# A change to a kernel

A Trainium2 kernel in Tile. Each change is traced through the code before it is run; then its result is given, and at the end why.

## The inputs

From the reference program:

~~~python
kernel_name = 'mk_adj_resnorm_d2_adj_512_022de6'
def setup_inputs(seed: int = 0):
    np.random.seed(seed)
    _w = jnp.asarray
    def _rec_inputs():
        import jax
        import jax.numpy as jnp
        _gk = jax.random.key(seed)
        x = -0.0002928 + 1 * jax.random.normal(jax.random.fold_in(_gk, 1), (32, 512, 512), jnp.float32)
        _w = (1.0 + jnp.arange(512, dtype=jnp.float32)) ** -0.5
        _w = _w / _w.mean()
        _pij = jnp.clip(0.03125 * _w[:, None] * _w[None, :], 0.0, 1.0)
        _a = jax.random.uniform(jax.random.fold_in(_gk, 2), (512, 512)) < _pij
        _a = jnp.logical_or(_a, jnp.eye(512, dtype=bool))
        _af = _a.astype(jnp.float32)
        adj = _af
        return x, adj
    x, adj = _rec_inputs()
    def _L0_gnn_setup():
        import jax, jax.numpy as jnp
        import numpy as np
        B, N, D = (4, 2048, 512)
        H, HD = (8, 64)
        key = jax.random.key(seed)
        ks = jax.random.split(key, 6)
        x = jax.random.normal(ks[0], (B, N, D), dtype=jnp.float32)
        adj = (jax.random.uniform(ks[1], (N, N)) < 0.1).astype(jnp.float32)
        adj = jnp.maximum(adj, jnp.eye(N, dtype=jnp.float32))
        s = 0.02
        Wq = jax.random.normal(ks[2], (D, H * HD), dtype=jnp.float32) * s
        Wk = jax.random.normal(ks[3], (D, H * HD), dtype=jnp.float32) * s
        Wv = jax.random.normal(ks[4], (D, H * HD), dtype=jnp.float32) * s
        bq = jnp.zeros((H * HD,), dtype=jnp.float32)
        bk = jnp.zeros((H * HD,), dtype=jnp.float32)
        bv = jnp.zeros((H * HD,), dtype=jnp.float32)
        return {'x': x, 'adj': adj, 'Wq': Wq, 'bq': bq, 'Wk': Wk, 'bk': bk, 'Wv': Wv, 'bv': bv}
    _L0_gnn_all = _L0_gnn_setup()
    _L0_gnn_in = {k: v for k, v in _L0_gnn_all.items() if k in ('Wq', 'bq', 'Wk', 'bk', 'Wv', 'bv', )}
    del _L0_gnn_all
    def _L1_gnn_setup():
        import jax, jax.numpy as jnp
        import numpy as np
        B, N, F_IN, F_OUT = (16, 2048, 512, 512)
        key = jax.random.key(seed)
        k1, k2, k3 = jax.random.split(key, 3)
        x = jax.random.normal(k1, (B, N, F_IN), dtype=jnp.float32)
        adj = jax.random.uniform(k2, (N, N), dtype=jnp.float32)
        bound = np.sqrt(6.0 / F_OUT)
        weight = jax.random.uniform(k3, (F_IN, F_OUT), dtype=jnp.float32, minval=-bound, maxval=bound)
        bias = jnp.zeros((F_OUT,), dtype=jnp.float32)
        return {'x': x, 'adj': adj, 'weight': weight, 'bias': bias}
    _L1_gnn_all = _L1_gnn_setup()
    _L1_gnn_in = {k: v for k, v in _L1_gnn_all.items() if k in ('weight', 'bias', )}
    del _L1_gnn_all
    return {
        "x": x,
        "adj": adj,
        "L0_gnn_Wq": _L0_gnn_in["Wq"],
        "L0_gnn_bq": _L0_gnn_in["bq"],
        "L0_gnn_Wk": _L0_gnn_in["Wk"],
        "L0_gnn_bk": _L0_gnn_in["bk"],
        "L0_gnn_Wv": _L0_gnn_in["Wv"],
        "L0_gnn_bv": _L0_gnn_in["bv"],
        "L1_gnn_weight": _L1_gnn_in["weight"],
        "L1_gnn_bias": _L1_gnn_in["bias"],
    }
~~~

## The kernel

This version passes the check below.

~~~python
from contextlib import ExitStack
import concourse.bass as bass
import concourse.tile as tile
from concourse import mybir
from concourse.bass import ts
from concourse.masks import make_identity
from concourse._compat import with_exitstack
F32 = mybir.dt.float32
I32 = mybir.dt.int32
U8 = mybir.dt.uint8
F32R = mybir.dt.float32r
AF = mybir.ActivationFunctionType
ALU = mybir.AluOpType
AX = mybir.AxisListType
P = 128
H = 8
HD = 64
EPS = 1e-5
MASKED = -1e9
FAR = 255.0
TINY = 1.1754943508222875e-38
CUT = 60.0
INV_LOW, INV_HIGH = 1e-25, 1e25
DEG_LOW, DEG_HIGH = 1e-12, 1e12
class InOrder:
    def __init__(self, tc, engine):
        self.tc, self.engine = tc, engine
    def __getattr__(self, name):
        op = getattr(self.engine, name)
        def pinned(*args, **kwargs):
            return self.tc.keep_in_program_order(op(*args, **kwargs))
        return pinned
@with_exitstack
def unshifted(
    ctx: ExitStack,
    tc: tile.TileContext,
    x: bass.AP,
    adj: bass.AP,
    Wq: bass.AP,
    bq: bass.AP,
    Wk: bass.AP,
    bk: bass.AP,
    Wv: bass.AP,
    bv: bass.AP,
    W1: bass.AP,
    b1: bass.AP,
    out: bass.AP,
):
    nc = tc.nc
    B, N, D = x.shape
    NT = N // P
    DT = D // P
    G = H // 2
    SCALE = 1.0 / HD**0.5
    tensor, vector, scalar, gpsimd = (InOrder(tc, e) for e in (nc.tensor, nc.vector, nc.scalar, nc.gpsimd))
    consts = ctx.enter_context(tc.tile_pool(name="consts", bufs=1))
    acts = ctx.enter_context(tc.tile_pool(name="acts", bufs=2))
    work = ctx.enter_context(tc.tile_pool(name="work", bufs=2))
    small = ctx.enter_context(tc.tile_pool(name="small", bufs=3))
    ps_mm = ctx.enter_context(tc.tile_pool(name="ps_mm", bufs=3, space=bass.MemoryType.PSUM))
    ps_sc = ctx.enter_context(tc.tile_pool(name="ps_sc", bufs=2, space=bass.MemoryType.PSUM))
    ps_av = ctx.enter_context(tc.tile_pool(name="ps_av", bufs=1, space=bass.MemoryType.PSUM))
    HALF = N // 2
    X = {}
    XT = consts.tile([P, 7, 2, HALF], F32, name="xT")
    def load_x(b, j):
        if b == 0 and j == 1:
            X[b, j] = work.tile([P, 8, DT, 32], F32, name="x1", tag="e", bufs=6)
        else:
            X[b, j] = acts.tile([P, 8, DT, 32], F32, name="x", bufs=1)
        for q in range(4):
            nc.sync.dma_start(
                X[b, j][32 * q : 32 * (q + 1)],
                x[b, ts(j, HALF), ts(q, P)].rearrange("(k s) (t r) -> s k t r", s=32, r=32),
            )
    def turn(b, j):
        vector.transpose(
            XT[:, 2 * j : 2 * j + 2].rearrange("p i u (k s) -> p (i u) k s", s=32),
            X.pop((b, j)).rearrange("p k t r -> p t k r"),
        )
        if j == 0 and b:
            load_x(b, 1)
    def combine(b, at):
        to, a, c = ((4, 2, 0), (5, 3, 4), (6, 3, 2), (2, 5, 1))[at]
        engine = gpsimd if b else vector
        engine.tensor_tensor(XT[:, to], XT[:, a], XT[:, c], ALU.subtract)
    R = {}
    def load_residual(b):
        if b < B - 2:
            t = acts.tile([P, NT, D], F32, name="xr", tag="zT", bufs=1)
            R[b] = [t[:, i, :] for i in range(NT)]
        elif b == B - 2:
            R[b] = [XT[:, i].rearrange("p u o -> p (u o)") for i in range(NT)]
        else:
            t = [acts.tile([P, 2, D], F32, name="xr2", tag="kq", bufs=5) for _ in range(2)]
            R[b] = [t[i // 2][:, i % 2, :] for i in range(NT)]
        for i in range(NT):
            nc.sync.dma_start(R[b][i], x[b, ts(i, P), :])
    def load_parts(w, name, engine):
        t = consts.tile([P, 7, 2, HALF], F32, name=name)
        for i in range(2):
            for q in range(4):
                engine.dma_start(
                    t[32 * q : 32 * (q + 1), 2 * i : 2 * i + 2].rearrange("r j u o -> r (j u) o"),
                    w[ts(q, P), ts(i, HALF)].rearrange("(t r) o -> r t o", r=32),
                )
        return t
    def weigh_part(t, engine, at):
        to, a, c, op = (
            (4, 2, 3, ALU.add), (5, 4, 0, ALU.subtract), (6, 0, 2, ALU.subtract), (2, 1, 5, ALU.subtract)
        )[at]
        engine.tensor_tensor(t[:, to], t[:, a], t[:, c], op)
    def weigh(t, engine):
        for at in range(4):
            weigh_part(t, engine, at)
    def load_row(v, name, engine):
        t = consts.tile([P, v.shape[0]], F32, name=name)
        engine.dma_start(t, bass.AP(tensor=v.tensor, offset=v.offset, ap=[[0, P], [1, v.shape[0]]]))
        return t
    def load_column(v, name):
        t = consts.tile([P, DT], F32, name=name)
        nc.sync.dma_start(t, v.rearrange("(t p) -> p t", p=P))
        return t
    load_x(0, 0)
    load_x(0, 1)
    wv = load_parts(Wv, "wv", nc.scalar)
    bv_r = load_row(bv, "bv_r", nc.scalar)
    bk_c = load_column(bk, "bk_c")
    bq_c = load_column(bq, "bq_c")
    wk = load_parts(Wk, "wk", nc.sync)
    wq = load_parts(Wq, "wq", nc.sync)
    adj_sb = acts.tile([P, NT, N], F32, name="yT")
    nc.sync.dma_start(adj_sb, adj.rearrange("(t p) o -> p t o", p=P))
    w1 = consts.tile([P, 7, 2, HALF], F32, name="w1")
    for i in range(2):
        nc.sync.dma_start(
            w1[:, 2 * i : 2 * i + 2].rearrange("p j u o -> p (j u) o"),
            W1[:, ts(i, HALF)].rearrange("(t p) o -> p t o", p=P),
        )
    b1_r = load_row(b1, "b1_r", nc.sync)
    ident = consts.tile([P, P], F32, name="ident")
    make_identity(nc, ident)
    minus_half = consts.tile([P, NT], F32, name="minus_half")
    gpsimd.memset(minus_half, -0.5)
    half = consts.tile([P, NT], F32, name="half")
    gpsimd.memset(half, 0.5)
    sel = consts.tile([P, 2, 32], F32, name="sel")
    gpsimd.memset(sel, 0.0)
    for c in range(2):
        gpsimd.memset(sel[:, c, c : c + 1], 1.0)
    FINE = consts.tile([P, B], F32, name="fine")
    maskT = consts.tile([P, NT, N], U8, name="maskT")
    adjT = consts.tile([P, NT, N], F32R, name="adjT")
    dis = consts.tile([P, NT], F32, name="dis")
    lost = consts.tile([P, NT], F32, name="lost")
    def adjacency(m):
        p = ps_mm.tile([P, N], F32, name="mm")
        for n in range(NT):
            tensor.transpose(p[:, ts(n, P)], adj_sb[:, n, ts(m, P)], ident)
        vector.tensor_scalar(maskT[:, m, :], p, 0.0, FAR, op0=ALU.is_equal, op1=ALU.mult)
        vector.tensor_copy(adjT[:, m, :], p)
        off = work.tile([P, N], F32, name="off", tag="e", bufs=6)
        vector.tensor_tensor(off, p, adjT[:, m, :], ALU.not_equal)
        vector.tensor_reduce(lost[:, m : m + 1], off, AX.X, ALU.add)
    deg = consts.tile([P, NT], F32, name="deg")
    rdeg = consts.tile([P, NT], F32, name="rdeg")
    eps2 = consts.tile([P, NT], F32, name="eps2")
    plain = consts.tile([P, NT], F32, name="plain")
    def degrees():
        vector.tensor_reduce(deg, adj_sb, AX.X, ALU.add)
        safe = consts.tile([P, NT], F32, name="safe")
        vector.tensor_scalar(safe, deg, DEG_LOW, None, op0=ALU.max)
        gpsimd.tensor_tensor(dis, safe, minus_half, ALU.pow)
        gpsimd.tensor_tensor(rdeg, safe, half, ALU.pow)
        vector.tensor_scalar(eps2, safe, EPS, None, op0=ALU.mult)
        vector.tensor_scalar(plain, deg, DEG_LOW, None, op0=ALU.is_gt)
        vector.scalar_tensor_tensor(plain, deg, DEG_HIGH, plain, op0=ALU.is_lt, op1=ALU.mult)
    KQ, V = {}, {}
    bias = consts.tile([P, 2, DT], F32, name="bias")
    step = consts.tile([P, 2, 2], F32, name="step")
    def biases():
        vector.tensor_copy(bias[:, 0], bk_c)
        vector.tensor_scalar(bias[:, 1], bq_c, SCALE, None, op0=ALU.mult)
        vector.tensor_sub(step, bias[:, :, 2:], bias[:, :, :2])
    def value_biases():
        vector.tensor_sub(bv_r[:, HALF:], bv_r[:, HALF:], bv_r[:, :HALF])
    def seven(multiply, first, middle, out):
        t = {}
        def piece(k, i, j):
            p = ps_mm.tile([P, 2, HALF], F32, name="mm")
            multiply(p, i, j)
            if k == 0:
                t["e1"] = work.tile([P, 2, HALF], F32, name="e1", bufs=1)
                first(t["e1"], p)
            elif k == 1:
                vector.tensor_add(out(0, 0), t["e1"], p)
            elif k == 2:
                t["u1"] = t["e1"]
                vector.tensor_add(t["u1"], t["e1"], p)
            elif k == 3:
                t["u2"] = work.tile([P, 2, HALF], F32, name="u2", bufs=1)
                middle(t["u2"], t["u1"], p)
            elif k == 4:
                vector.tensor_add(out(1, 1), t["u2"], p)
                vector.tensor_add(t["u1"], t["u1"], p)
            elif k == 5:
                vector.tensor_sub(out(1, 0), t["u2"], p)
            elif k == 6:
                vector.tensor_add(out(0, 1), t["u1"], p)
        order = [(0, 0), (1, 1), (5, 5), (6, 6), (4, 4), (3, 2), (2, 3)]
        return [(2.1, piece, (k, *args)) for k, args in enumerate(order)]
    def values_of(b):
        def multiply(p, i, j):
            for r in range(2):
                for u in range(2):
                    tensor.matmul(
                        p[:, r, :], XT[:, j, u, ts(r, P)], wv[:, i, u, :],
                        start=u == 0, stop=u == 1,
                    )
        def first(e1, p):
            V[b] = acts.tile([P, NT, D], F32, name="v")
            vector.tensor_add(e1, p, bv_r[:, None, :HALF].to_broadcast([P, 2, HALF]))
        def middle(u2, u1, p):
            vector.tensor_add(u2, u1, p)
            vector.tensor_add(u2, u2, bv_r[:, None, HALF:].to_broadcast([P, 2, HALF]))
        def out(i, j):
            return V[b][:, 2 * j : 2 * j + 2, ts(i, HALF)]
        return seven(multiply, first, middle, out)
    def keys_and_queries(b, r):
        def multiply(p, i, j):
            for c, w in enumerate((wk, wq)):
                for u in range(2):
                    tensor.matmul(
                        p[:, c, :], w[:, i, u, ts(r, P)], XT[:, j, u, :],
                        start=u == 0, stop=u == 1,
                    )
        def first(e1, p):
            for g in (r, r + 2):
                KQ[b, g] = acts.tile([P, 2, N], F32, name="kq", bufs=5)
            for c in range(2):
                scalar.activation(e1[:, c], p[:, c], AF.Identity, bias=bias[:, c, r : r + 1], scale=1.0)
        def middle(u2, u1, p):
            for c in range(2):
                vector.scalar_tensor_tensor(
                    u2[:, c], u1[:, c], step[:, c, r : r + 1], p[:, c], op0=ALU.add, op1=ALU.add
                )
        def out(i, j):
            return KQ[b, r + 2 * i][:, :, ts(j, HALF)]
        return seven(multiply, first, middle, out)
    def turns(b):
        return [(0, turn, (b, 0))], [(0, turn, (b, 1))] + [(0, combine, (b, k)) for k in range(4)]
    E, ACC, AV, SM, YT, HI, LO = {}, {}, {}, {}, {}, {}, {}
    def scores(s):
        b, g, jj = s
        E[s] = [work.tile([P, 2, N], F32, name="e", bufs=6) for _ in range(2)]
        for l in range(2):
            j = 2 * jj + l
            e = E[s][l]
            p = ps_sc.tile([P, 2, N], F32, name="sc")
            for k in range(2):
                r = slice(k * HD, (k + 1) * HD)
                tensor.matmul(p[:, k, :], KQ[b, g][r, 0, ts(j, P)], KQ[b, g][r, 1, :], start=True, stop=True)
            vector.scalar_tensor_tensor(
                e, p, CUT, maskT[:, j, None, :].to_broadcast([P, 2, N]), op0=ALU.min, op1=ALU.subtract
            )
            scalar.activation(e, e, AF.Exp)
    def accumulate(s):
        b, g, jj = s
        n = 2 * ORDER.index(g) + jj
        a = None
        if b == B - 1:
            if n in (2, 6, 7):
                a = XT[:, 0:2] if n == 7 else XT[:, 4:6]
                a = a.rearrange("p k u o -> p k (u o)")
            elif n == 3:
                a = acts.tile([P, 2, N], F32, name="acc3", tag="kq", bufs=5)
        if a is None and (jj == 0 or b == B - 1):
            a = work.tile([P, 2, N], F32, name="acc", bufs=2)
        if a is not None:
            ACC.setdefault((b, g), []).append(a)
            gpsimd.tensor_add(a, E[s][0], E[s][1])
        else:
            for l in range(2):
                gpsimd.tensor_add(ACC[b, g][0], ACC[b, g][0], E[s][l])
    def values(s):
        b, g, jj = s
        e = E.pop(s)
        if jj == 0:
            AV[b, g] = ps_av.tile([P, N], F32, name="av")
        av = AV[b, g]
        for l in range(2):
            j = 2 * jj + l
            for k in range(2):
                tensor.matmul(
                    av[k * HD : (k + 1) * HD, :], V[b][:, j, ts(2 * g + k, HD)], e[l][:, k, :],
                    start=j == 0, stop=j == NT - 1,
                )
        if jj == 0:
            return
        yb = work.tile([P, 4, NT, 32], F32, name="yb", bufs=1)
        vector.transpose(
            yb.rearrange("p l i s -> p i l s"), av.rearrange("p (i r l) -> p i l r", i=NT, l=4)
        )
        if g == ORDER[0]:
            YT[b] = acts.tile([P, NT, D], F32, name="yT")
        for q in range(4):
            nc.sync.dma_start(
                YT[b][:, :, (4 * g + q) * 32 : (4 * g + q + 1) * 32],
                yb[32 * q : 32 * (q + 1)],
            )
    def sums(b, c):
        p = ps_mm.tile([P, N], F32, name="mm")
        for q in range(4):
            parts = ACC[b, ORDER[2 * c + q // 2]]
            for k, a in enumerate(parts):
                tensor.matmul(
                    p[32 * q : 32 * (q + 1), :], sel[:, c, :], a[:, q % 2, :],
                    start=k == 0, stop=k == len(parts) - 1,
                )
        if c == 0:
            SM[b] = work.tile([P, N], F32, name="sT", bufs=1)
            if b < B - 1:
                scalar.copy(SM[b], p)
            else:
                vector.tensor_scalar(SM[b], p, 1e-36, None, op0=ALU.max)
        else:
            vector.scalar_tensor_tensor(SM[b], p, 1e-36, SM[b], op0=ALU.max, op1=ALU.add)
    def statistics(y, mv):
        st = small.tile([P, 6], F32, name="st")
        vector.bn_stats(st, y)
        vector.bn_aggr(mv, st)
    def roots(mv, eps):
        k = mv.shape[1]
        ve = small.tile([P, k], F32, name="ve")
        if eps is None:
            vector.tensor_scalar(ve, mv[:, :, 1], EPS, None, op0=ALU.add)
        else:
            vector.tensor_tensor(ve, mv[:, :, 1], eps, ALU.add)
        low = small.tile([P, k], F32, name="nmu")
        vector.tensor_scalar(low, mv[:, :, 0], -1.0, None, op0=ALU.mult)
        rstd = small.tile([P, k], F32, name="rstd")
        gpsimd.tensor_tensor(rstd, ve, minus_half[:, :k], ALU.pow)
        add = small.tile([P, k], F32, name="add")
        gpsimd.tensor_tensor(add, low, rstd, ALU.mult)
        return rstd, add
    def finish(b):
        t = {}
        def inverse(cs):
            sT = SM[b]
            p = ps_mm.tile([P, NT, 2, 2, 32], F32, name="mm")
            for i in range(NT):
                tensor.transpose(p[:, i].rearrange("p a k r -> p (a k r)"), sT[:, ts(i, P)], ident)
            if cs[0] == 0:
                t["inv"] = small.tile([P, NT, H], F32, name="inv")
            inv = t["inv"].rearrange("p i (a c k) -> p i a c k", a=2, c=2)
            for c in cs:
                vector.reciprocal(inv[:, :, :, c], p[:, :, :, :, c])
        def judge():
            inv = t["inv"].rearrange("p i h -> p (i h)")
            low = small.tile([P, NT * H], F32, name="low")
            vector.tensor_scalar(low, inv, INV_LOW, None, op0=ALU.is_gt)
            vector.scalar_tensor_tensor(low, inv, INV_HIGH, low, op0=ALU.is_lt, op1=ALU.mult)
            vector.tensor_reduce(FINE[:, b : b + 1], low, AX.X, ALU.add)
        def add(i):
            y = YT[b][:, i, :]
            vector.tensor_mul(
                y.rearrange("p (h d) -> p h d", h=H), y.rearrange("p (h d) -> p h d", h=H),
                t["inv"][:, i, :, None].to_broadcast([P, H, HD]),
            )
            gpsimd.tensor_add(y, y, R[b][i])
        def add_half(i, c):
            y = YT[b][:, i, :].rearrange("p (a c k d) -> p a c k d", a=2, c=2, k=2)
            r = R[b][i].rearrange("p (a c q) -> p a c q", a=2, c=2)
            inv = t["inv"][:, i, :].rearrange("p (a c k) -> p a c k", a=2, c=2)
            for a in range(2):
                vector.tensor_mul(
                    y[:, a, c], y[:, a, c], inv[:, a, c, :, None].to_broadcast([P, 2, HD])
                )
            to = y[:, :, c].rearrange("p a k d -> p a (k d)")
            gpsimd.tensor_add(to, to, r[:, :, c])
        def measure(i):
            if i == 0:
                t["mv"] = small.tile([P, NT, 2], F32, name="mv")
            statistics(YT[b][:, i, :], t["mv"][:, i, :])
        def root():
            t["rstd"], t["add"] = roots(t["mv"], None)
        def norm(i):
            if i == 0:
                if b < B - 1:
                    HI[b], LO[b] = (acts.tile([P, NT, D], F32R, name=k, bufs=1) for k in ("hi", "lo"))
                    LO[b] = [LO[b][:, k, :] for k in range(NT)]
                else:
                    HI[b] = acts.tile([P, NT, D], F32R, name="hi2", tag="v")
                    lo = [acts.tile([P, 2, D], F32R, name="lo2", tag="kq", bufs=5) for _ in range(2)]
                    LO[b] = [lo[k // 2][:, k % 2, :] for k in range(NT)]
            x1 = YT[b][:, i, :]
            scalar.activation(
                x1, x1, AF.Identity, bias=t["add"][:, i : i + 1], scale=t["rstd"][:, i : i + 1]
            )
            scalar.activation(HI[b][:, i, :], x1, AF.Copy, scale=dis[:, i : i + 1])
        def split(i):
            x1 = YT[b][:, i, :]
            vector.scalar_tensor_tensor(
                LO[b][i], x1, dis[:, i : i + 1], HI[b][:, i, :], op0=ALU.mult, op1=ALU.subtract
            )
            gpsimd.tensor_add(x1, x1, b1_r)
        def grow(i):
            x1 = YT[b][:, i, :]
            scalar.activation(x1, x1, AF.Copy, scale=rdeg[:, i : i + 1])
        def block(f):
            return [(0, f, (i,)) for i in range(NT)]
        return dict(
            early=[(0.6, inverse, ((0,),))] + [(0, add_half, (i, 0)) for i in range(NT)],
            late=[(0.6, inverse, ((1,),))] + [(0, add_half, (i, 1)) for i in range(NT)],
            inverse=[(0.6, inverse, ((0, 1),))], add=block(add), measure=block(measure), root=[(0, root, ())],
            judge=[(0, judge, ())], norm=block(norm), split=block(split), grow=block(grow),
        )
    def weave(side, main):
        out, done = [], 0
        for k, piece in enumerate(main):
            due = len(side) * (k + 1) // len(main)
            out += side[done:due] + [piece]
            done = due
        return out + side[done:]
    def convolve(b):
        t = {}
        last = b == B - 1
        def first(d):
            p = ps_mm.tile([P, N], F32, name="mm")
            for m in range(NT):
                tensor.matmul(p, HI[b][:, m, ts(d, P)], adjT[:, m, :], start=m == 0, stop=False)
                tensor.matmul(p, LO[b][m][:, ts(d, P)], adjT[:, m, :], start=False, stop=m == NT - 1)
            take(d, p, scalar.copy)
        def block(m):
            if m == 0:
                t["p"] = [ps_sc.tile([P, 2, N], F32, name="sc") for _ in range(2)]
            for d in range(DT):
                p = t["p"][d // 2][:, d % 2]
                tensor.matmul(p, HI[b][:, m, ts(d, P)], adjT[:, m, :], start=m == 0, stop=False)
                tensor.matmul(p, LO[b][m][:, ts(d, P)], adjT[:, m, :], start=False, stop=m == NT - 1)
        def unload(d):
            take(d, t["p"][d // 2][:, d % 2], vector.tensor_copy if d % 2 else scalar.copy)
        def take(d, p, copy):
            if d == 0:
                t["z"] = acts.tile([P, 4, 2, HALF], F32, name="zT", bufs=1)
            i, u = divmod(d, 2)
            z = t["z"].rearrange("p (j i) u n -> p j i u n", i=2)
            copy(z[:, :, i, u], p.rearrange("p (j n) -> p j n", j=2))
        def slot(k):
            return t["z"][:, k] if k < 4 else t["parts"][:, k - 4]
        def combine(at):
            if at == 0:
                t["parts"] = acts.tile([P, 3, 2, HALF], F32, name="parts", tag="hi", bufs=1)
            to, a, c = ((4, 2, 0), (5, 3, 4), (6, 3, 2), (2, 5, 1))[at]
            engine = vector if last and at < 2 else gpsimd
            engine.tensor_tensor(slot(to), slot(a), slot(c), ALU.subtract)
        def of(tile, i, j):
            return tile[:, 2 * j : 2 * j + 2, ts(i, HALF)]
        def second(k, i, j):
            p = ps_mm.tile([P, 2, HALF], F32, name="mm")
            for r in range(2):
                for u in range(2):
                    tensor.matmul(
                        p[:, r, :], slot(j)[:, u, ts(r, P)], w1[:, i, u, :], start=u == 0, stop=u == 1
                    )
            if k == 0:
                tags = dict(tag="lo", bufs=1) if b < B - 3 or b == B - 2 else dict(tag="v")
                t["y"] = acts.tile([P, NT, D], F32, name="y", **tags)
                t["e1"] = work.tile([P, 2, HALF], F32, name="e1", bufs=1)
                scalar.copy(t["e1"], p)
            y = t["y"]
            if k == 0:
                vector.tensor_add(of(y, 0, 0), of(YT[b], 0, 0), p)
            elif k == 1:
                vector.tensor_add(of(y, 0, 0), of(y, 0, 0), p)
            elif k == 2:
                vector.tensor_add(t["e1"], t["e1"], p)
                gpsimd.tensor_add(of(y, 0, 1), of(YT[b], 0, 1), t["e1"])
            elif k == 3:
                t["u2"] = work.tile([P, 2, HALF], F32, name="u2", bufs=1)
                vector.tensor_add(t["u2"], t["e1"], p)
                gpsimd.tensor_add(of(y, 1, 0), of(YT[b], 1, 0), t["u2"])
                gpsimd.tensor_add(of(y, 1, 1), of(YT[b], 1, 1), t["u2"])
            elif k == 4:
                vector.tensor_add(of(y, 0, 1), of(y, 0, 1), p)
            elif k == 5:
                vector.tensor_sub(of(y, 1, 0), of(y, 1, 0), p)
            elif k == 6:
                vector.tensor_add(of(y, 0, 1), of(y, 0, 1), p)
                vector.tensor_add(of(y, 1, 1), of(y, 1, 1), p)
        def measure(n):
            if n == 0:
                t["mv"] = small.tile([P, NT, 2], F32, name="mv2")
            statistics(t["y"][:, n, :], t["mv"][:, n, :])
        def root(n, k):
            t[n] = roots(t["mv"][:, n : n + k], eps2[:, n : n + k])
        def store(n, at):
            y = t["y"][:, n, :]
            rstd, add = (a[:, n - at : n - at + 1] for a in t[at])
            if last and n == NT - 1:
                vector.tensor_scalar(y, y, rstd, add, op0=ALU.mult, op1=ALU.add)
            else:
                scalar.activation(y, y, AF.Identity, bias=add, scale=rstd)
            nc.sync.dma_start(out[b, ts(n, P), :], y)
        order = [(0, 0), (1, 1), (5, 5), (6, 6), (2, 3), (3, 2), (4, 4)]
        return dict(
            first=[(2.1, first, (d,)) for d in range(DT)],
            block=[(2.1, block, (m,)) for m in range(NT)],
            unload=[(0, unload, (d,)) for d in range(DT)],
            parts=[(0, combine, (k,)) for k in range(4)],
            second=[(2.1, second, (k, *args)) for k, args in enumerate(order)],
            measure=[(0, measure, (n,)) for n in range(NT)],
            root=[(0, root, (0, NT))],
            store=[(0, store, (n, 0)) for n in range(NT)],
            roots=[(0, root, (n, 2)) for n in (0, 2)],
            stores=[(0, store, (n, n - n % 2)) for n in range(NT)],
        )
    def run(pieces, share=1.0):
        due = share * sum(c for c, _, _ in pieces)
        done = 0
        while pieces and (done < due or share == 1.0):
            c, f, args = pieces.pop(0)
            f(*args)
            done += c
    ORDER = (0, 2, 1, 3)
    blocks = [(b, g) for b in range(B) for g in ORDER]
    S = len(blocks)
    weigh(wv, gpsimd)
    run(sum(turns(0), []))
    weigh(wk, gpsimd)
    scalar.activation(wq[:, :4], wq[:, :4], AF.Copy, scale=SCALE)
    first = values_of(0)
    run(first[:2])
    value_biases()
    biases()
    if B > 1:
        load_x(1, 0)
    run(first[2:])
    masks = [(0, adjacency, (m,)) for m in range(NT)]
    first = keys_and_queries(0, 0)
    run(first[:1])
    weigh(wq, vector)
    run(first[1:])
    run(weave(masks, keys_and_queries(0, 1)))
    one, two = turns(1)
    run(one)
    side, rest, held = [], [], None
    for k in range(S + 1):
        b, at = divmod(k, G)
        if at == 1:
            run(side)
            if b:
                load_residual(b - 1)
            if b + 2 < B:
                load_x(b + 2, 0)
            if b + 1 < B:
                main, kq = values_of(b + 1) + keys_and_queries(b + 1, 0), keys_and_queries(b + 1, 1)
                turn0, turn1 = turns(b + 2) if b + 2 < B else ([], [])
                main += kq[:5]
            if b == 0:
                w1_parts = [(0, weigh_part, (w1, gpsimd, i)) for i in range(4)]
                side = main[:7] + [(0, degrees, ())] + weave(w1_parts, main[7:]) + turn0 + kq[5:] + turn1
            elif b < B - 1:
                f, c = finish(b - 1), convolve(b - 1)
                norm, split, grow = f["norm"], f["split"], f["grow"]
                add, measure = f["add"], f["measure"]
                beside = {
                    0: rest[:1], 1: rest[1:2], 2: rest[2:3], 4: rest[3:4], 5: rest[4:5] + f["inverse"],
                    6: rest[5:6] + add[:2], 7: rest[6:] + add[2:], 9: measure[:2], 10: measure[2:3],
                    11: measure[3:] + f["root"], 12: f["judge"], 13: norm[:2], 14: norm[2:3] + split[:1],
                    15: norm[3:] + split[1:2], 16: split[2:3], 17: split[3:], 18: turn0,
                }
                side = sum(([piece] + beside.get(i, []) for i, piece in enumerate(main)), [])
                side += c["first"] + c["parts"] + grow + kq[5:] + turn1[:1]
                if b < B - 2:
                    s = c["second"]
                    side += s[:1] + turn1[1:2] + s[1:4] + turn1[2:3] + s[4:5] + turn1[3:4]
                    side += s[5:6] + c["measure"][:1] + turn1[4:] + s[6:] + c["measure"][1:2]
                    rest = c["measure"][2:] + c["root"] + c["store"]
                else:
                    held = c
            else:
                f, c = finish(b - 1), convolve(b - 1)
                s, norm, split = held["second"], f["norm"], f["split"]
                side = s[:1] + f["inverse"] + s[1:2] + f["add"][:2] + s[2:3] + f["add"][2:] + s[3:4] + f["measure"][:2]
                side += s[4:5] + f["measure"][2:] + f["root"] + s[5:6] + f["judge"] + held["measure"][:2] + s[6:]
                spread = norm[:2] + held["measure"][2:3] + split[:1] + norm[2:3] + held["measure"][3:] + split[1:2]
                spread += held["root"] + norm[3:] + split[2:] + held["store"]
                side += [(0.5, *piece[1:]) for piece in spread] + c["first"] + c["parts"] + f["grow"]
        if k < S:
            scores((*blocks[k], 0))
        if k:
            values((*blocks[k - 1], 0))
            values((*blocks[k - 1], 1))
            if k % 2 == 0:
                sums(blocks[k - 1][0], (k - 1) % G // 2)
        if k < S:
            accumulate((*blocks[k], 0))
            scores((*blocks[k], 1))
            accumulate((*blocks[k], 1))
        if k == 0:
            run(two)
        if k == S - 2:
            load_residual(B - 1)
            last = finish(B - 1)
        if k == S - 1:
            run(last["early"])
        run(side, 1.0 / (G - (at - 1) % G))
    f, e = last, convolve(B - 1)
    s, norm, split, block, add = c["second"], f["norm"], f["split"], e["block"], f["late"][1:]
    run(s[:2] + f["late"][:1] + add[:2] + s[2:3] + add[2:] + s[3:4] + f["measure"] + f["root"] + s[4:5])
    run(norm[:2] + s[5:6] + split[:1] + block[:1] + norm[2:3] + split[1:2] + s[6:] + block[1:2])
    run(norm[3:] + split[2:3] + block[2:3] + split[3:] + block[3:] + f["judge"])
    count = small.tile([P, 1], F32, name="count")
    more = small.tile([P, 1], F32, name="more")
    ones = small.tile([P, 1], F32, name="ones")
    bad = small.tile([1, 1], I32, name="bad")
    vector.tensor_reduce(count, FINE, AX.X, ALU.add)
    vector.tensor_reduce(more, lost, AX.X, ALU.add)
    vector.tensor_sub(count, count, more)
    vector.tensor_reduce(more, plain, AX.X, ALU.add)
    vector.tensor_add(count, count, more)
    vector.memset(ones, 1.0)
    run(e["unload"] + e["parts"] + f["grow"])
    s, tail = e["second"], c["measure"] + c["root"] + c["store"]
    run(s[:1] + tail[:1] + s[1:2] + tail[1:2] + s[2:3] + tail[2:3] + s[3:4] + tail[3:5] + s[4:5])
    p = ps_mm.tile([1, 1], F32, name="mm")
    tensor.matmul(p, count, ones, start=True, stop=True)
    vector.tensor_scalar(bad, p, -1.0, float(P * B * NT * H + N), op0=ALU.mult, op1=ALU.add)
    run(s[5:6] + e["measure"][:2] + e["roots"][:1] + tail[5:7] + s[6:] + e["measure"][2:] + e["roots"][1:])
    run(e["stores"][:2] + tail[7:] + e["stores"][2:])
    return nc.values_load(bad, min_val=0, max_val=P * B * NT * H + N * N + N)
@with_exitstack
def general(
    ctx: ExitStack,
    tc: tile.TileContext,
    x: bass.AP,
    adj: bass.AP,
    Wq: bass.AP,
    bq: bass.AP,
    Wk: bass.AP,
    bk: bass.AP,
    Wv: bass.AP,
    bv: bass.AP,
    W1: bass.AP,
    b1: bass.AP,
    out: bass.AP,
):
    nc = tc.nc
    B, N, D = x.shape
    NT = N // P
    DT = D // P
    SCALE = 1.0 / HD**0.5
    consts = ctx.enter_context(tc.tile_pool(name="consts", bufs=1))
    acts = ctx.enter_context(tc.tile_pool(name="acts", bufs=2))
    work = ctx.enter_context(tc.tile_pool(name="work", bufs=3))
    small = ctx.enter_context(tc.tile_pool(name="small", bufs=4))
    ps_mm = ctx.enter_context(tc.tile_pool(name="ps_mm", bufs=2, space=bass.MemoryType.PSUM))
    ps_sc = ctx.enter_context(tc.tile_pool(name="ps_sc", bufs=2, space=bass.MemoryType.PSUM))
    ps_tr = ctx.enter_context(tc.tile_pool(name="ps_tr", bufs=2, space=bass.MemoryType.PSUM))
    ps_av = ctx.enter_context(tc.tile_pool(name="ps_av", bufs=2, space=bass.MemoryType.PSUM))
    X = {}
    def load_x(b):
        X[b] = acts.tile([P, NT, D], F32, name="x")
        nc.sync.dma_start(X[b], x[b].rearrange("(t p) d -> p t d", p=P))
    def load_weight(w, name, pool=consts):
        t = pool.tile([P, DT, w.shape[1]], F32, name=name)
        nc.sync.dma_start(t, w.rearrange("(t p) o -> p t o", p=P))
        return t
    def load_row(v, name):
        t = consts.tile([P, v.shape[0]], F32, name=name)
        nc.sync.dma_start(t, bass.AP(tensor=v.tensor, offset=v.offset, ap=[[0, P], [1, v.shape[0]]]))
        return t
    def load_column(v, name):
        t = consts.tile([P, DT], F32, name=name)
        nc.sync.dma_start(t, v.rearrange("(t p) -> p t", p=P))
        return t
    load_x(0)
    wq = load_weight(Wq, "wq")
    wk = load_weight(Wk, "wk")
    bk_c = load_column(bk, "bk_c")
    bq_c = load_column(bq, "bq_c")
    wv = load_weight(Wv, "wv")
    bv_r = load_row(bv, "bv_r")
    adj_sb = load_weight(adj, "ob", acts)
    w1 = load_weight(W1, "w1")
    b1_r = load_row(b1, "b1_r")
    ident = consts.tile([P, P], F32, name="ident")
    make_identity(nc, ident)
    minus_half = consts.tile([P, NT], F32, name="minus_half")
    nc.gpsimd.memset(minus_half, -0.5)
    bq_s = consts.tile([P, DT], F32, name="bq_s")
    nc.vector.tensor_scalar(bq_s, bq_c, SCALE, None, op0=ALU.mult)
    mask = consts.tile([P, NT, N], F32, name="mask")
    nc.vector.tensor_scalar(mask, adj_sb, 0.0, MASKED, op0=ALU.is_equal, op1=ALU.mult)
    naT = consts.tile([P, NT, N], F32, name="naT")
    def norm_adj():
        deg = consts.tile([P, NT], F32, name="deg")
        nc.vector.tensor_reduce(deg, adj_sb, AX.X, ALU.add)
        pos = consts.tile([P, NT], F32, name="pos")
        nc.vector.tensor_scalar(pos, deg, 0.0, None, op0=ALU.is_gt)
        safe = consts.tile([P, NT], F32, name="safe")
        nc.vector.tensor_scalar(safe, deg, TINY, None, op0=ALU.max)
        root = consts.tile([P, NT], F32, name="root")
        nc.gpsimd.tensor_tensor(root, safe, minus_half, ALU.pow)
        dis = consts.tile([P, NT], F32, name="dis")
        nc.vector.tensor_mul(dis, root, pos)
        for n in range(NT):
            nc.vector.tensor_scalar(adj_sb[:, n, :], adj_sb[:, n, :], dis[:, n : n + 1], None, op0=ALU.mult)
        for m in range(NT):
            p = ps_mm.tile([P, N], F32, name="mm")
            for n in range(NT):
                nc.tensor.transpose(p[:, ts(n, P)], adj_sb[:, n, ts(m, P)], ident)
            nc.vector.tensor_scalar(naT[:, m, :], p, dis[:, m : m + 1], None, op0=ALU.mult)
    QT, KT, V = {}, {}, {}
    def project(b):
        xb = X[b]
        xT = acts.tile([P, DT, N], F32, name="xT", bufs=1)
        for d in range(DT):
            p = ps_mm.tile([P, N], F32, name="mm")
            for n in range(NT):
                nc.tensor.transpose(p[:, ts(n, P)], xb[:, n, ts(d, P)], ident)
            nc.scalar.copy(xT[:, d, :], p)
        QT[b] = acts.tile([P, DT, N], F32, name="qT")
        KT[b] = acts.tile([P, DT, N], F32, name="kT")
        V[b] = acts.tile([P, NT, D], F32, name="v")
        for w, bias, scale, to in ((wk, bk_c, 1.0, KT[b]), (wq, bq_s, SCALE, QT[b])):
            for o in range(DT):
                p = ps_mm.tile([P, N], F32, name="mm")
                for d in range(DT):
                    nc.tensor.matmul(p, w[:, d, ts(o, P)], xT[:, d, :], start=d == 0, stop=d == DT - 1)
                nc.scalar.activation(to[:, o, :], p, AF.Identity, bias=bias[:, o : o + 1], scale=scale)
        for n in range(NT):
            p = ps_mm.tile([P, D], F32, name="mm")
            for d in range(DT):
                nc.tensor.matmul(p, xT[:, d, ts(n, P)], wv[:, d, :], start=d == 0, stop=d == DT - 1)
            nc.vector.tensor_add(V[b][:, n, :], p, bv_r)
    E, ET, SUMS, AV, X1 = {}, {}, {}, {}, {}
    def scores(s):
        b, i, h = s
        r = slice((h % 2) * HD, (h % 2 + 1) * HD)
        p = ps_sc.tile([P, N], F32, name="sc")
        nc.tensor.matmul(p, QT[b][r, h // 2, ts(i, P)], KT[b][r, h // 2, :], start=True, stop=True)
        neg = work.tile([P, N], F32, name="neg")
        low = small.tile([P, 1], F32, name="low")
        nc.vector.tensor_tensor_reduce(
            neg, p, mask[:, i, :], scale=-1.0, scalar=3.4028234663852886e38, op0=ALU.add, op1=ALU.min, accum_out=low
        )
        if h == 0:
            SUMS[b, i] = small.tile([P, H], F32, name="sums")
        E[s] = work.tile([P, N], F32, name="e", bufs=4)
        nc.scalar.activation(
            E[s], neg, AF.Exp, bias=low, scale=-1.0, accum_out=SUMS[b, i][:, h : h + 1]
        )
    def turn(s):
        e = E.pop(s)
        p = ps_tr.tile([P, NT, P], F32, name="tr")
        for j in range(NT):
            nc.tensor.transpose(p[:, j, :], e[:, ts(j, P)], ident)
        ET[s] = work.tile([P, NT, P], F32, name="eT")
        if s[2] % 2:
            nc.vector.tensor_copy(ET[s], p)
        else:
            nc.scalar.copy(ET[s], p)
    def layer_norm(to, y):
        st = small.tile([P, 6], F32, name="st")
        nc.vector.bn_stats(st, y)
        mv = small.tile([P, 2], F32, name="mv")
        nc.vector.bn_aggr(mv, st)
        ve = small.tile([P, 1], F32, name="ve")
        nc.vector.tensor_scalar(ve, mv[:, 1:2], EPS, None, op0=ALU.add)
        rstd = small.tile([P, 1], F32, name="rstd")
        nc.gpsimd.tensor_tensor(rstd, ve, minus_half[:, 0:1], ALU.pow)
        nc.vector.tensor_scalar(to, y, mv[:, 0:1], rstd, op0=ALU.subtract, op1=ALU.mult)
    def values(s):
        b, i, h = s
        if h == 0:
            AV[b, i] = ps_av.tile([P, H, HD], F32, name="av")
        av = AV[b, i]
        et = ET.pop(s)
        for j in range(NT):
            nc.tensor.matmul(
                av[:, h, :], et[:, j, :], V[b][:, j, ts(h, HD)], start=j == 0, stop=j == NT - 1
            )
        if h < H - 1:
            return
        inv = small.tile([P, H], F32, name="inv")
        nc.vector.reciprocal(inv, SUMS.pop((b, i)))
        y = work.tile([P, D], F32, name="y")
        nc.vector.tensor_mul(
            y.rearrange("p (h d) -> p h d", h=H), av, inv[:, :, None].to_broadcast([P, H, HD])
        )
        nc.gpsimd.tensor_add(y, y, X[b][:, i, :])
        if i == 0:
            X1[b] = acts.tile([P, NT, D], F32, name="x1")
        layer_norm(X1[b][:, i, :], y)
    def convolve(b):
        x1 = X1.pop(b)
        zT = acts.tile([P, DT, N], F32, name="zT", bufs=1)
        for d in range(DT):
            p = ps_mm.tile([P, N], F32, name="mm")
            for m in range(NT):
                nc.tensor.matmul(p, x1[:, m, ts(d, P)], naT[:, m, :], start=m == 0, stop=m == NT - 1)
            nc.scalar.copy(zT[:, d, :], p)
        ob = acts.tile([P, NT, D], F32, name="ob")
        for n in range(NT):
            xb1 = work.tile([P, D], F32, name="xb1", bufs=2)
            nc.gpsimd.tensor_add(xb1, x1[:, n, :], b1_r)
            p = ps_mm.tile([P, D], F32, name="mm")
            for d in range(DT):
                nc.tensor.matmul(p, zT[:, d, ts(n, P)], w1[:, d, :], start=d == 0, stop=d == DT - 1)
            y = work.tile([P, D], F32, name="y")
            nc.vector.tensor_add(y, p, xb1)
            layer_norm(ob[:, n, :], y)
        nc.sync.dma_start(out[b].rearrange("(t p) d -> p t d", p=P), ob)
    steps = [(b, i, h) for b in range(B) for i in range(NT) for h in range(H)]
    S = len(steps)
    PER = NT * H
    project(0)
    norm_adj()
    for k in range(S + 3):
        if k < S:
            b, at = divmod(k, PER)
            if at == PER // 2 and b + 1 < B:
                project(b + 1)
            scores(steps[k])
        if 2 <= k < S + 2:
            turn(steps[k - 2])
        if k >= 3:
            values(steps[k - 3])
            b, at = divmod(k - 3, PER)
            if at == 0 and b + 1 < B:
                load_x(b + 1)
            if at == 8 and b:
                convolve(b - 1)
    convolve(B - 1)
def kernel_body(tc: tile.TileContext, *args: bass.AP):
    bad = unshifted(tc, *args)
    with tc.If(bad > 0):
        general(tc, *args)
_INS = [
    "x",
    "adj",
    "L0_gnn_Wq",
    "L0_gnn_bq",
    "L0_gnn_Wk",
    "L0_gnn_bk",
    "L0_gnn_Wv",
    "L0_gnn_bv",
    "L1_gnn_weight",
    "L1_gnn_bias",
]
_OUTS = [((32, 512, 512), "float32")]
def kernel(**inputs):
    import numpy as _np
    import concourse.bacc as _bacc
    import concourse.tile as _tile
    from concourse import mybir as _mybir
    from concourse.bass_utils import run_bass_kernel_spmd as _run
    nc = _bacc.Bacc("TRN2", target_bir_lowering=False, num_devices=1)
    arrays, args = {}, []
    for name in _INS:
        a = _np.ascontiguousarray(inputs[name])
        arrays[f"in_{name}_dram"] = a
        args.append(nc.dram_tensor(f"in_{name}_dram", a.shape, _mybir.dt.from_np(a.dtype), kind="ExternalInput").ap())
    for i, (shape, dtype) in enumerate(_OUTS):
        dt = _mybir.dt.from_np(_np.dtype(dtype))
        args.append(nc.dram_tensor(f"out_{i}_dram", shape, dt, kind="ExternalOutput").ap())
    with _tile.TileContext(nc) as tc:
        kernel_body(tc, *args)
    r = _run(nc, [arrays], core_ids=[0])
    got = tuple(r.results[0][f"out_{i}_dram"] for i in range(len(_OUTS)))
    return got[0]
~~~

## The check

Each version is built for the chip and then run in the instruction-level simulator with its race detector on. The run must end, and the outputs must be finite and agree with the reference within bounds. A version can fail by a data race, a semaphore race, a deadlock, NaN or inf, wrong values, a read of memory that it has not written, or a refusal by the build. The simulator fills memory that was never written with NaN and refuses most reads of bytes that still belong to an earlier tile. Tile gives a tile its slot at its first write; tiles of one tag take their slots in the order in which the code first writes them, while other ready work may be reordered; a deadlock over slots is found when the kernel is built.

## Change 1, to the kernel above

~~~diff
--- before.py
+++ after.py
@@ -89,11 +89,9 @@
         if b < B - 2:
             t = acts.tile([P, NT, D], F32, name="xr", tag="zT", bufs=1)
             R[b] = [t[:, i, :] for i in range(NT)]
-        elif b == B - 2:
-            R[b] = [XT[:, i].rearrange("p u o -> p (u o)") for i in range(NT)]
         else:
-            t = [acts.tile([P, 2, D], F32, name="xr2", tag="kq", bufs=5) for _ in range(2)]
-            R[b] = [t[i // 2][:, i % 2, :] for i in range(NT)]
+            t = XT if b == B - 2 else wk
+            R[b] = [t[:, i].rearrange("p u o -> p (u o)") for i in range(NT)]
         for i in range(NT):
             nc.sync.dma_start(R[b][i], x[b, ts(i, P), :])
     def load_parts(w, name, engine):
@@ -269,11 +267,9 @@
         n = 2 * ORDER.index(g) + jj
         a = None
         if b == B - 1:
-            if n in (2, 6, 7):
-                a = XT[:, 0:2] if n == 7 else XT[:, 4:6]
-                a = a.rearrange("p k u o -> p k (u o)")
-            elif n == 3:
-                a = acts.tile([P, 2, N], F32, name="acc3", tag="kq", bufs=5)
+            if n > 1:
+                t, at = ((wq, 0), (wq, 2), (wq, 4), (wk, 4), (wv, 4), (XT, 4))[n - 2]
+                a = t[:, at : at + 2].rearrange("p k u o -> p k (u o)")
         if a is None and (jj == 0 or b == B - 1):
             a = work.tile([P, 2, N], F32, name="acc", bufs=2)
         if a is not None:
@@ -302,7 +298,10 @@
             yb.rearrange("p l i s -> p i l s"), av.rearrange("p (i r l) -> p i l r", i=NT, l=4)
         )
         if g == ORDER[0]:
-            YT[b] = acts.tile([P, NT, D], F32, name="yT")
+            if b < B - 1:
+                YT[b] = acts.tile([P, NT, D], F32, name="yT")
+            else:
+                YT[b] = wv[:, :NT].rearrange("p k u o -> p k (u o)")
         for q in range(4):
             nc.sync.dma_start(
                 YT[b][:, :, (4 * g + q) * 32 : (4 * g + q + 1) * 32],
@@ -442,7 +441,7 @@
             take(d, t["p"][d // 2][:, d % 2], vector.tensor_copy if d % 2 else scalar.copy)
         def take(d, p, copy):
             if d == 0:
-                t["z"] = acts.tile([P, 4, 2, HALF], F32, name="zT", bufs=1)
+                t["z"] = XT[:, :4] if last else acts.tile([P, 4, 2, HALF], F32, name="zT", bufs=1)
             i, u = divmod(d, 2)
             z = t["z"].rearrange("p (j i) u n -> p j i u n", i=2)
             copy(z[:, :, i, u], p.rearrange("p (j n) -> p j n", j=2))
@@ -450,7 +449,7 @@
             return t["z"][:, k] if k < 4 else t["parts"][:, k - 4]
         def combine(at):
             if at == 0:
-                t["parts"] = acts.tile([P, 3, 2, HALF], F32, name="parts", tag="hi", bufs=1)
+                t["parts"] = XT[:, 4:] if last else acts.tile([P, 3, 2, HALF], F32, name="parts", tag="hi", bufs=1)
             to, a, c = ((4, 2, 0), (5, 3, 4), (6, 3, 2), (2, 5, 1))[at]
             engine = vector if last and at < 2 else gpsimd
             engine.tensor_tensor(slot(to), slot(a), slot(c), ALU.subtract)
@@ -581,12 +580,15 @@
                     held = c
             else:
                 f, c = finish(b - 1), convolve(b - 1)
-                s, norm, split = held["second"], f["norm"], f["split"]
-                side = s[:1] + f["inverse"] + s[1:2] + f["add"][:2] + s[2:3] + f["add"][2:] + s[3:4] + f["measure"][:2]
-                side += s[4:5] + f["measure"][2:] + f["root"] + s[5:6] + f["judge"] + held["measure"][:2] + s[6:]
-                spread = norm[:2] + held["measure"][2:3] + split[:1] + norm[2:3] + held["measure"][3:] + split[1:2]
-                spread += held["root"] + norm[3:] + split[2:] + held["store"]
-                side += [(0.5, *piece[1:]) for piece in spread] + c["first"] + c["parts"] + f["grow"]
+                s, norm, split, add = held["second"], f["norm"], f["split"], f["add"]
+                ending = {
+                    S - 3: s[:1] + f["inverse"] + s[1:2] + add[:2] + s[2:3] + add[2:],
+                    S - 2: s[3:4] + f["measure"][:2] + s[6:] + f["measure"][2:] + f["root"] + f["judge"],
+                    S - 1: s[4:5] + norm[:3] + split[:1] + s[5:6] + norm[3:] + split[1:],
+                    S: [],
+                }
+        if k == S - 2:
+            load_residual(B - 1)
         if k < S:
             scores((*blocks[k], 0))
         if k:
@@ -600,17 +602,20 @@
             accumulate((*blocks[k], 1))
         if k == 0:
             run(two)
-        if k == S - 2:
-            load_residual(B - 1)
+        if k >= S - 3:
+            run(ending[k])
+        else:
+            run(side, 1.0 / (G - (at - 1) % G))
+        if k == S - 1:
             last = finish(B - 1)
-        if k == S - 1:
             run(last["early"])
-        run(side, 1.0 / (G - (at - 1) % G))
-    f, e = last, convolve(B - 1)
-    s, norm, split, block, add = c["second"], f["norm"], f["split"], e["block"], f["late"][1:]
-    run(s[:2] + f["late"][:1] + add[:2] + s[2:3] + add[2:] + s[3:4] + f["measure"] + f["root"] + s[4:5])
-    run(norm[:2] + s[5:6] + split[:1] + block[:1] + norm[2:3] + split[1:2] + s[6:] + block[1:2])
-    run(norm[3:] + split[2:3] + block[2:3] + split[3:] + block[3:] + f["judge"])
+    end, e = last, convolve(B - 1)
+    s, first, norm, split, block, add = c["second"], c["first"], end["norm"], end["split"], e["block"], end["late"][1:]
+    run(first[:1] + end["late"][:1] + add[:2] + first[1:2] + add[2:] + first[2:3] + end["measure"][:2] + first[3:])
+    run(end["measure"][2:] + end["root"] + c["parts"] + f["grow"] + held["measure"] + s[:1] + norm[:1] + s[1:2])
+    run(norm[1:2] + split[:1] + s[2:3] + block[:1] + norm[2:3] + split[1:2] + s[3:4] + block[1:2] + norm[3:])
+    run(split[2:3] + s[4:5] + block[2:3] + split[3:] + block[3:] + e["unload"] + e["parts"] + s[5:] + end["grow"])
+    run(held["root"] + end["judge"])
     count = small.tile([P, 1], F32, name="count")
     more = small.tile([P, 1], F32, name="more")
     ones = small.tile([P, 1], F32, name="ones")
@@ -621,14 +626,13 @@
     vector.tensor_reduce(more, plain, AX.X, ALU.add)
     vector.tensor_add(count, count, more)
     vector.memset(ones, 1.0)
-    run(e["unload"] + e["parts"] + f["grow"])
     s, tail = e["second"], c["measure"] + c["root"] + c["store"]
-    run(s[:1] + tail[:1] + s[1:2] + tail[1:2] + s[2:3] + tail[2:3] + s[3:4] + tail[3:5] + s[4:5])
+    run(held["store"] + s[:1] + tail[:1] + s[1:2] + tail[1:2] + s[2:3] + tail[2:3] + s[3:4] + tail[3:5] + s[4:5])
     p = ps_mm.tile([1, 1], F32, name="mm")
     tensor.matmul(p, count, ones, start=True, stop=True)
     vector.tensor_scalar(bad, p, -1.0, float(P * B * NT * H + N), op0=ALU.mult, op1=ALU.add)
     run(s[5:6] + e["measure"][:2] + e["roots"][:1] + tail[5:7] + s[6:] + e["measure"][2:] + e["roots"][1:])
-    run(e["stores"][:2] + tail[7:] + e["stores"][2:])
+    run(tail[7:] + e["stores"])
     return nc.values_load(bad, min_val=0, max_val=P * B * NT * H + N * N + N)
 @with_exitstack
 def general(
~~~

### Trace

1. The diff, hunk by hunk.
   - `load_residual`: b=30 keeps XT slots 0-3; b=31 moves from tag "kq" to `wk[:, i]`, slots 0-3.
   - `accumulate`, b=31: n=2..7 go to wq 0:2, wq 2:4, wq 4:6, wk 4:6, wv 4:6, XT 4:6. Only n=0,1 keep tag "acc".
   - `values`: YT[31] becomes `wv[:, :NT]`; "yT" serves the other batches.
   - `take` and `combine`: for the last batch z is `XT[:, :4]` and parts is `XT[:, 4:]`.
   - Loop: a dict `ending` for k=125..128, an earlier `load_residual(31)`, and `last = finish(B - 1)` at k=127.
   - Tail: c["first"], c["parts"], f["grow"], held measure, root and store now come after the loop, in a new interleaving.

2. Numbers: B=32, G=4, S=128, and k runs 0..128. Block 124 is (31, g0), block 127 is (31, g3). For b=31 the `at == 1` branch is k=125, with f=finish(30), c=convolve(30), held=convolve(29).

3. Are wk, wq and wv dead when they are reused? Their last readers are values_of(31) and keys_and_queries(31, 0/1), in `main` and `kq` of the side list built at k=121. At k=125 `run(side)` has share 1.0 and empties the list before anything else.
   - YT[31] is first written in `values((31,0,1))` at k=125, after that line.
   - n=2 and n=3 are accumulated at k=125, after it too.
   - `load_residual(31)` is at k=126.
   Every overwrite is later in the traced order, so the tracked write-after-read dependencies cover them. Nothing later reads them as weights.

4. Do the new tenants overlap? wq holds n=2,3,4 in 0:2, 2:4, 4:6. wk holds R[31] in 0:4 and n=5 in 4:6. wv holds YT[31] in 0:4 and n=6 in 4:6. XT holds R[30] in 0:4 and n=7 in 4:6. The index `[n - 2]` runs 0..5 over six entries. Views are [P,2,2,256] merged to [P,2,512], the shape of `E[s][0]`; the GpSimd add is SBUF only and fp32. All disjoint.

5. XT later: `load_residual(30)` writes it at k=125 after keys_and_queries(31). f["add"] reads it in `ending[S - 3]`. n=7 is written at k=127 and read by `sums(31, 1)` at k=128. z31 is written by `e["unload"]` in the fourth tail run, and parts31 by `e["parts"]` right after. `take` for d=0..3 covers i,u in {0,1} and both j, so all four slots are written before `combine` reads them. Slot 6 is written by combine 2 before use.

6. Does f in the endings have its inputs? `sums(30, 1)` ran at k=124 (k-1=123, 123%4//2=1), so SM[30] is complete; f["inverse"] reads it at k=125, and SM[31] takes the single "sT" slot at k=126. YT[30] had its last group at k=124. Then measure, root and judge at k=126, norm and split at k=127: each after its producer.

7. Held pieces are reordered: s[6:] runs at k=126, s[4:5] and s[5:6] at k=127. Does piece 6 need pieces 4 or 5? It does `of(y,0,1) += p` and `of(y,1,1) += p`; both quarters were begun by pieces 2 and 3 (k=125, k=126). Pieces 4 and 5 only add or subtract. The order commutes up to rounding.
   Why it matters: pieces 2, 3, 6 use `slot(5)`, `slot(6)`, `slot(4)`, all in parts29 under tag "hi" with one slot. HI[30] is first written at norm 0 in `ending[S - 1]`, after piece 6. No circular wait.

8. Other one-slot tags.
   - "zT": z29 is last read by held piece 5 at k=127; z30 is first written by `first[:1]` after the loop.
   - "lo": LO[30] is last read in first[3]; y30 (b=30, tag "lo") is first written at s[:1] in the second tail run.
   - "hi": parts30 comes in the second run, after first[3:].
   - "e1" and "u2": held ends at piece 3 at k=126; c30 begins after the loop and finishes its pieces in the fourth run, before e["second"].

9. Tag "v", two slots: V[30], V[31], y29, hi2, y31. y29 takes V[30]'s place at k=125, since V[30] was last read at k=124. hi2 is written in norm[:1] of the second run, after V[31]'s last read at k=128. y31 needs y29 gone: `run(held["store"] + s[:1] ...` puts the held stores before e["second"] piece 0. Is held["root"] before those stores? `run(held["root"] + end["judge"])` is. A store behind y31's write would have been a cycle; this line closes it.

10. Small tags with three slots. "rstd"/"add" sequence: f30, end31, held29, c30, e first, e second. c30 replaces f30 (norm at k=127 done), e first replaces end31 (norm in third run done), e second replaces held29 (stores done). c30's remaining `tail[7:]` still finds its own. "mv2" has held, c30, e: exactly three.

11. Tail order per batch. end: late inverse, add, measure, root, norm 0, norm 1, split 0, block 0, norm 2, split 1, block 1, norm 3, split 2, block 2, split 3, block 3. Each block m follows split m. `f["grow"]` follows f's split and precedes `s[:1]`, which reads YT[30]. `end["grow"]` precedes e["second"]. The "sc" tiles of block are taken after scores ended; each d keeps its own bank (512 fp32 is 2 KiB, which the Trainium skill's PSUM page gives as one bank), so interleaved start flags do not clear a neighbour's bits.

12. early at k=127: add_half(i,0) touches heads 0,1,4,5, groups 0 and 2, whose YT[31] columns come from values at k=125 and 126; SM[31] half is from k=126; R[31] was loaded at k=126. FINE column 31 is judged in the fifth run, before `count` is reduced.

13. At k=128 `ending[S]` is an empty list, so `run` returns at once. `f` is still finish(30) after the loop. Tags "kq" and "yT" lose tenants and nothing grows.

14. Forecast: no fault found. The riskiest new access is the reuse of weight tiles as live buffers at k=125, closed by `run(side)` under `at == 1`; next is y31's slot, closed by `held["store"]` ahead of `s[:1]`. What remains is the chance of a missed slot ordering. The version should pass.

Verdict before the run: it passes the check (chance of passing: 88 in 100).

### Result

The version passed the check. It also gave the right result on a Trainium2 chip.

## Why change 1 passed

A near version deadlocked:

~~~text
DeadlockException: Deadlock detected!
Tile yT_16894 (needed by I-16895, InstDMACopy from kernel.py::307) is waiting for a slot of tag 'yT' (without tag= or offset=, a tile's tag is its name) of pool 'acts' (bufs=2); all of that tag's slots are held by yT_15893, yT_16428.
Tile yb_16973 (needed by I-16974, InstStreamTranspose from kernel.py::31) is waiting for a slot of tag 'yb' (without tag= or offset=, a tile's tag is its name) of pool 'work' (bufs=1); all of that tag's slots are held by yb_16892.
[cut]
~~~

From that version to this one:

~~~diff
--- before.py
+++ after.py
@@ -90,9 +90,7 @@
             t = acts.tile([P, NT, D], F32, name="xr", tag="zT", bufs=1)
             R[b] = [t[:, i, :] for i in range(NT)]
-        elif b == B - 2:
-            R[b] = [XT[:, i].rearrange("p u o -> p (u o)") for i in range(NT)]
         else:
-            t = [acts.tile([P, 2, D], F32, name="xr2", tag="kq", bufs=5) for _ in range(2)]
-            R[b] = [t[i // 2][:, i % 2, :] for i in range(NT)]
+            t = XT if b == B - 2 else wk
+            R[b] = [t[:, i].rearrange("p u o -> p (u o)") for i in range(NT)]
         for i in range(NT):
             nc.sync.dma_start(R[b][i], x[b, ts(i, P), :])
@@ -270,9 +268,7 @@
         a = None
         if b == B - 1:
-            if n in (2, 6, 7):
-                a = XT[:, 0:2] if n == 7 else XT[:, 4:6]
-                a = a.rearrange("p k u o -> p k (u o)")
-            elif n == 3:
-                a = acts.tile([P, 2, N], F32, name="acc3", tag="kq", bufs=5)
+            if n > 1:
+                t, at = ((wq, 0), (wq, 2), (wq, 4), (wk, 4), (wv, 4), (XT, 4))[n - 2]
+                a = t[:, at : at + 2].rearrange("p k u o -> p k (u o)")
         if a is None and (jj == 0 or b == B - 1):
             a = work.tile([P, 2, N], F32, name="acc", bufs=2)
@@ -303,5 +299,8 @@
         )
         if g == ORDER[0]:
-            YT[b] = acts.tile([P, NT, D], F32, name="yT")
+            if b < B - 1:
+                YT[b] = acts.tile([P, NT, D], F32, name="yT")
+            else:
+                YT[b] = wv[:, :NT].rearrange("p k u o -> p k (u o)")
         for q in range(4):
             nc.sync.dma_start(
@@ -589,5 +588,5 @@
                     S: [],
                 }
-        if k == S - 1:
+        if k == S - 2:
             load_residual(B - 1)
         if k < S:
@@ -629,5 +628,5 @@
     vector.memset(ones, 1.0)
     s, tail = e["second"], c["measure"] + c["root"] + c["store"]
-    run(s[:1] + held["store"] + tail[:1] + s[1:2] + tail[1:2] + s[2:3] + tail[2:3] + s[3:4] + tail[3:5] + s[4:5])
+    run(held["store"] + s[:1] + tail[:1] + s[1:2] + tail[1:2] + s[2:3] + tail[2:3] + s[3:4] + tail[3:5] + s[4:5])
     p = ps_mm.tile([1, 1], F32, name="mm")
     tensor.matmul(p, count, ones, start=True, stop=True)
~~~

The easiest place to break was the first write of YT[31], in `values((31,0,1))` at k=125. It comes before the last read of YT[29], which held piece 3 makes only in `ending[S - 2]` at k=126.

The near version still drew YT[31] from tag "yT". Its message reports yT_16894 waiting while yT_15893 and yT_16428, likely YT[29] and YT[30], hold both slots. The copies that need the new tile read yb_16892, so the one yb slot stays held. The next block's transpose, I-16974, then waits for yb. In the written order it stands on VectorE ahead of piece 3's `vector.tensor_add(t["u2"], t["e1"], p)`. The GpSimd adds that release YT[29] need that u2, so the wait closes on itself. The message is cut; this last link is read from the code.

`YT[b] = wv[:, :NT].rearrange("p k u o -> p k (u o)")` removes the request. wv is free by then: values_of(31), its last reader, heads the side list built at k=121, and that list is empty by the end of k=124. The deciding rule is slot waiting, stated by the message and the check. The build stopped the near version, so nothing reached a chip.

The trace in hindsight. The forecast was right, but the risk behind the message, YT[31] against YT[29] through yb, was never traced; step 13 notes only that "yT" loses tenants.

Step 3 decided weight reuse. Its "At k=125 `run(side)` has share 1.0 and empties the list" is wrong about when: at k=124 the share is already 1/(4-3)=1.0, so the call at k=125 finds an empty list. Step 14 repeats it. The conclusion stands.

Step 9's "y31 needs y29 gone" is false: hi2 holds the other "v" slot and was last read in block[3], in the fourth tail run. Its "would have been a cycle" also fails (not run): held stores use `scalar.activation` and sync, while y31's first write is `vector.tensor_add`. Step 14's "y31's slot, closed by `held["store"]` ahead of `s[:1]`" rests on the same error.

The pass settles step 14's doubt about missed slot ordering.

To carry over. When work that last reads a tile moves later than the first write of a new tile of the same tag, list the slot holders and follow every in-order engine between the two, including one-slot staging tiles such as yb.
